# A change to a kernel

A Trainium2 kernel in raw Bass. Each change is traced through the code before it is run; then its result is given, and at the end why.

## The inputs

From the reference program:

~~~python
kernel_name = 'mk_seq_postln_d1_jaxref_r8_59e7ca'
~~~

The reference program's inputs, by name, type and shape:

~~~text
L0_attn_x: float32 [32, 256, 128]
L0_attn_W_in: float32 [512, 128]
L0_attn_conv_w: float32 [256, 1, 4]
L0_attn_conv_b: float32 [256]
L0_attn_W_x: float32 [33, 256]
L0_attn_A_log: float32 [256, 16]
L0_attn_D_param: float32 [256]
L0_attn_W_dt: float32 [256, 1]
L0_attn_b_dt: float32 [256]
L0_attn_W_out: float32 [128, 256]
L0_ffn_w1_w: float32 [512, 128]
L0_ffn_w1_s: float32 [512]
L0_ffn_w2_w: float32 [512, 128]
L0_ffn_w2_s: float32 [512]
L0_ffn_h1_w: float32 [512, 512]
L0_ffn_h1_s: float32 [512]
L0_ffn_h2_w: float32 [512, 512]
L0_ffn_h2_s: float32 [512]
L0_ffn_w3_w: float32 [128, 512]
L0_ffn_w3_s: float32 [128]
~~~

## The kernel

This version passes the check below. Parts that the changes do not touch are left out, as marked.

~~~python
from contextlib import ExitStack
import numpy as np
import concourse.bass as bass
from concourse import mybir
F32 = mybir.dt.float32
ALU = mybir.AluOpType
ACT = mybir.ActivationFunctionType
P = 128
SEQS, SEQ, DM = 32, 256, 128
DI, NS, TAPS = 256, 16, 4
NC = DI // P
HID = 512
NH = HID // P
TB = 512
NT = TB // P
PER = TB // SEQ
NB = SEQS * SEQ // TB
TILES = NS * NC
STEPS = TILES // 2
HALF = STEPS // NC
# ... lines 21 to 24 left out
P_PAIRS = 4
AHEAD = 6
LAG = 2
EPS = 1e-5
CW, CB, AL, DP, WD, BD = 0, 4, 5, 21, 22, 23
CHP = 24
def build(nc, xT, xtok, win, wx, chp, wout, w1, w2, h1, h2, w3, scales, w3s, ident_in, out):
    with ExitStack() as ctx:
        def sb(name, shape, dt=F32):
            return ctx.enter_context(nc.sbuf_tensor(name, shape, dt))
# ... lines 35 to 38 left out
        win_sb = sb("win_sb", [P, 2 * DI])
        wx_sb = sb("wx_sb", [P, NC, 2 * NS + 1])
        wdt = sb("wdt", [P, NC, P])
        wout_sb = sb("wout_sb", [P, NC, DM])
        w1_sb = sb("w1_sb", [P, HID])
        w2_sb = sb("w2_sb", [P, HID])
        h1_sb = sb("h1_sb", [P, NH, HID])
        h2_sb = sb("h2_sb", [P, NH, HID])
        w3_sb = sb("w3_sb", [P, NH, DM])
        w3s_sb = sb("w3s_sb", [P, DM])
        chp_sb = sb("chp_sb", [P, NC, CHP])
        sc_sb = sb("sc_sb", [P, 4, NH])
        negA = sb("negA", [P, NC, NS])
        ident = sb("ident", [P, P])
        diagD = sb("diagD", [P, NC, P])
        mhalf = sb("mhalf", [P, NT])
# ... lines 55 to 61 stand in the diff
        rows = sb("rows", [2 * NS, TB])
        bbc = sb("bbc", [P, NS, TB])
        cbc = sb("cbc", [P, NS, TB])
        dA = sb("dA", [P, DA_RING, TB])
        hb = sb("hb", [P, 2 * H_PAIRS, TB])
# ... lines 67 to 73 stand in the diff
        g1 = sb("g1", [P, NH, TB])
        up = g1
        relu = g1[:, NC:2 * NC, :]
        g2 = hid
        r2 = sb("r2", [P, NT, DM])
        yo = r2
        st1, mv1, ve1, rs1 = sb("st1", [P, NT, 6]), sb("mv1", [P, NT, 2]), sb("ve1", [P, NT]), sb("rs1", [P, NT])
        st2, mv2, ve2, rs2 = sb("st2", [P, NT, 6]), sb("mv2", [P, NT, 2]), sb("ve2", [P, NT]), sb("rs2", [P, NT])
        taker = sb("taker", [P, 1])
        scr = nc.dram_tensor("scr", [2, 2 * NS * TB], F32, kind="Internal").ap()
        U = [ps(f"U{i}", [P, TB]) for i in range(2)]
        X = ps("X", [P, TB])
        Y = [ps(f"Y{c}", [P, NT, P]) for c in range(NC)]
        G = [ps(f"G{i}", [P, TB]) for i in range(3)]
        s_first, s_wx, s_weights = sem("s_first"), sem("s_wx"), sem("s_weights")
        s_ready = sem("s_ready")
        s_zero, s_wdt, s_diag, s_aexp, s_aneg, s_w3s = (sem("s_zero"), sem("s_wdt"), sem("s_diag"), sem("s_aexp"),
                                                        sem("s_aneg"), sem("s_w3s"))
        s_xT, s_xtok = sem("s_xT"), sem("s_xtok")
        s_ip, s_conv0, s_tap, s_xs = sem("s_ip"), sem("s_conv0"), sem("s_tap"), sem("s_xs")
        s_z, s_zc, s_zs = sem("s_z"), sem("s_zc"), sem("s_zs")
        s_pr, s_rows, s_store = sem("s_pr"), sem("s_rows"), sem("s_store")
        s_bbc = [sem(f"s_bbc{q}") for q in range(NQ)]
        s_cbc = [sem(f"s_cbc{q}") for q in range(NQ)]
        s_dtb, s_pre, s_soft, s_dt, s_xdt = sem("s_dtb"), sem("s_pre"), sem("s_soft"), sem("s_dt"), sem("s_xdt")
        s_dA, s_u, s_h, s_p, s_y = sem("s_dA"), sem("s_u"), sem("s_h"), sem("s_p"), sem("s_y")
        s_gy, s_gt, s_gts, s_op = sem("s_gy"), sem("s_gt"), sem("s_gts"), sem("s_op")
        s_r1, s_l1, s_rs1, s_x1, s_x1t, s_x1c = (sem("s_r1"), sem("s_l1"), sem("s_rs1"), sem("s_x1"), sem("s_x1t"),
                                                 sem("s_x1c"))
        s_ga, s_sg, s_up, s_upc, s_hid = sem("s_ga"), sem("s_sg"), sem("s_up"), sem("s_upc"), sem("s_hid")
        s_h1, s_g1, s_h2, s_g2, s_w3 = sem("s_h1"), sem("s_g1"), sem("s_h2"), sem("s_g2"), sem("s_w3")
        s_r2, s_l2, s_rs2, s_yo, s_out = sem("s_r2"), sem("s_l2"), sem("s_rs2"), sem("s_yo"), sem("s_out")
        def halves(x):
            return x.rearrange("p (s t) -> p s t", s=PER)
        def flat(x):
# ... lines 109 to 133 stand in the diff
            def load_xT(b):
                sp.dma_start(xT_sb[:], xT[:, bass.ts(b, TB)]).then_inc(s_xT, 16)
            def store_rows(b, par):
                sp.wait_ge(s_rows, b + 1)
                sp.dma_start(scr[par].rearrange("(n t) -> n t", n=2 * NS), rows[:]).then_inc(s_store, 16)
            def broadcast(b, par, q):
                piece = scr[par:par + 1, q * QN * TB:(q + 1) * QN * TB]
                sp.dma_start(flat(bbc[:, q * QN:(q + 1) * QN, :]), piece.to_broadcast([P, QN * TB])).then_inc(s_bbc[q], 16)
            def broadcast_C(b, par, q):
                piece = scr[par:par + 1, (NS + q * QN) * TB:(NS + (q + 1) * QN) * TB]
                sp.dma_start(flat(cbc[:, q * QN:(q + 1) * QN, :]), piece.to_broadcast([P, QN * TB])).then_inc(s_cbc[q], 16)
            load_xT(0)
            sp.dma_start(win_sb[:], win).then_inc(s_first, 16)
            sp.dma_start(chp_sb[:], chp).then_inc(s_first, 16)
            sp.dma_start(ident[:], ident_in).then_inc(s_first, 16)
            sp.dma_start(wx_sb[:], wx.rearrange("(c p) m -> p c m", p=P)).then_inc(s_wx, 16)
            sp.dma_start(sc_sb[:], scales).then_inc(s_weights, 16)
            sp.dma_start(wout_sb[:], wout.rearrange("(c p) m -> p c m", p=P)).then_inc(s_weights, 16)
            sp.wait_ge(s_ip, 2)
            sp.wait_ge(s_z, 2)
            load_xT(1)
            store_rows(0, 0)
            sp.wait_ge(s_store, 16)
            for q in range(NQ):
                broadcast(0, 0, q)
                broadcast_C(0, 0, q)
            sp.dma_start(w1_sb[:], w1).then_inc(s_weights, 16)
            sp.dma_start(w2_sb[:], w2).then_inc(s_weights, 16)
            sp.dma_start(h1_sb[:], h1.rearrange("(c p) m -> p c m", p=P)).then_inc(s_weights, 16)
# ... lines 163 to 180 stand in the diff
                if scan and back:
                    sp.wait_ge(s_r1, F + 1)
                if front:
                    store_rows(A, 1 - par)
                    sp.wait_ge(s_store, 16 * A + 16)
                if scan:
                    sp.dma_start(xtok_sb[:], xtok[bass.ts(j, TB), :].rearrange("(t p) m -> p t m", p=P)).then_inc(s_xtok, 16)
                if front:
                    for q in range(NQ - 1):
                        sp.wait_ge(s_u, TILES * j + TILES // 2 + QN * (q + 1))
                        broadcast(A, 1 - par, q)
                        sp.wait_ge(s_p, STEPS * j + HALF + QN // 2 * (q + 1))
                        broadcast_C(A, 1 - par, q)
            rounds(sp, run)
            sp.wait_ge(s_out, 16 * NB)
        @block.gpsimd
        def _(pool):
            def add_dt(b, par):
                pool.wait_ge(s_soft, 2 * b + 2)
                nc.gpsimd.tensor_tensor(dt[:, par, :, :], relu, soft[:], ALU.add).then_inc(s_dt, 1)
            def output_term(j, v, first):
                c, n = divmod(2 * v, NS)
                if c == 0 and n % QN == 0:
                    pool.wait_ge(s_cbc[n // QN], 16 * j + 16)
                if v >= P_PAIRS or not first:
# ... lines 206 to 215 stand in the diff
                    last = nc.gpsimd.tensor_scalar(o[:, t, :], r[:, t, :], mv[:, t, 0:1], rs[:, t:t + 1],
                                                   ALU.subtract, ALU.mult)
# ... lines 218 to 235 stand in the diff
                    if v == 11 and front:
                        add_dt(A, 1 - par)
                    if scan:
                        c, n = output_term(j, v, first)
                        hs, qs = 2 * (v % H_PAIRS), 2 * (v % P_PAIRS)
                        nc.gpsimd.tensor_tensor(pb[:, qs:qs + 2, :], hb[:, hs:hs + 2, :], cbc[:, n:n + 2, :],
                                                ALU.mult).then_inc(s_p, 1)
            rounds(pool, run)
        @block.scalar
        def _(act):
            def decay(b, par, u, first):
                c, n = divmod(u, NS)
                if u % NS == 0:
                    act.wait_ge(s_dt, b + 1)
                if u >= DA_RING or not first:
                    act.wait_ge(s_h, TILES * b + u - DA_RING + 1)
                nc.scalar.activation(halves(dA[:, u % DA_RING, :])[:, :, 1:SEQ], halves(dt[:, par, c, :])[:, :, 1:SEQ],
# ... lines 253 to 259 stand in the diff
                    act.wait_ge(s_tap, 6 * b + 3 * c + 3)
# ... lines 261 to 267 stand in the diff
                nc.scalar.activation(z, z, ACT.Silu).then_inc(s_zs, 1)
            def copy_rows(b):
                act.wait_ge(s_pr, b + 1)
                if not (isinstance(b, int) and b == 0):
                    act.wait_ge(s_store, 16 * b)
# ... lines 273 to 281 stand in the diff
                act.wait_ge(s_pre, 4 * b + 4)
                nc.scalar.activation(a, a, ACT.Exp, scale=-1.0).then_inc(s_soft, 1)
                act.wait_ge(s_soft, 2 * b + 1)
# ... lines 285 to 297 stand in the diff
            copy_z(0, 0, 0)
            silu_conv(0, 0)
            copy_z(0, 0, 1)
            silu_z(0, 0)
            act.preload_act_table_set("natural_log_exp_and_others")
            copy_rows(0)
            softplus_pre(0)
            softplus_ln(0)
            for c in range(NC):
                nc.scalar.activation(negA[:, c, :], chp_sb[:, c, AL:AL + NS], ACT.Exp).then_inc(s_aexp, 1)
            act.wait_ge(s_aexp, NC)
            nc.scalar.mul(flat(negA[:]), flat(negA[:]), -1.0).then_inc(s_aneg, 1)
            act.wait_ge(s_aneg, 1)
# ... lines 311 to 319 stand in the diff
                    for u in (2 * v + AHEAD, 2 * v + AHEAD + 1):
                        if u < TILES and scan:
# ... lines 322 to 372 stand in the diff
            def taps(b, c):
                for s in range(1, TAPS):
                    k = TAPS - 1 - s
                    if s == 1:
                        dve.wait_ge(s_conv0, 2 * b + 1 + c)
# ... lines 378 to 384 stand in the diff
                dve.wait_ge(s_dt, b + 1)
                dve.wait_ge(s_xs, 2 * b + 1 + c)
                nc.vector.tensor_tensor(X[:], dt[:, par, c, :], xs[:, par, c, :], ALU.mult).then_inc(s_xdt, 1)
            def gate(b, par, c):
                dve.wait_ge(s_y, STEPS * b + HALF * (c + 1))
                dve.wait_ge(s_zs, b + 1)
                if not (isinstance(b, int) and b == 0):
                    dve.wait_ge(s_gt, 2 * b - 1 + c)
                cols = slice(c * P, (c + 1) * P)
                nc.vector.tensor_tensor(gy[:, :, cols], Y[c][:], zs[:, par, :, cols], ALU.mult).then_inc(s_gy, 1)
            def stats(r, st, mv, ve, s_r, s_l, b):
                dve.wait_ge(s_r, b + 1)
                for t in range(NT):
                    last = nc.vector.bn_stats(st[:, t, :], r[:, t, :])
                last.then_inc(s_l, 1)
                dve.wait_ge(s_l, 3 * b + 1)
                nc.vector.memset(taker[:], 0.0)
                for t in range(NT):
                    last = nc.vector.bn_aggr(mv[:, t, :], st[:, t, :])
                last.then_inc(s_l, 1)
                dve.wait_ge(s_l, 3 * b + 2)
                nc.vector.tensor_scalar(ve[:], mv[:, :, 1], EPS, None, ALU.add).then_inc(s_l, 1)
            nc.vector.memset(flat(dA[:]), 0.0).then_inc(s_zero, 1)
            dve.wait_ge(s_first, 16 * 3)
            for c in range(NC):
                taps(0, c)
            dve.wait_ge(s_wx, 16)
            for c in range(NC):
                nc.vector.tensor_copy(wdt[:, c, :], wx_sb[:, c, 2 * NS:2 * NS + 1].to_broadcast([P, P])).then_inc(s_wdt, 1)
            for c in range(NC):
# ... lines 415 to 423 stand in the diff
                        if c == 0 and n % QN == 0:
                            dve.wait_ge(s_bbc[n // QN], 16 * j + 16)
                        if n == 0:
                            dve.wait_ge(s_xdt, 2 * j + 1 + c)
                        for i in range(2):
                            if v > 0 or not first:
                                dve.wait_ge(s_h, TILES * j + 2 * v + i - 1)
                            nc.vector.tensor_tensor(U[i][:], X[:], bbc[:, n + i, :], ALU.mult).then_inc(s_u, 1)
                        if v >= H_PAIRS or not first:
                            dve.wait_ge(s_p, STEPS * j + v - H_PAIRS + 1)
                        for i in range(2):
                            u = 2 * v + i
                            dve.wait_ge(s_dA, TILES * j + u + 1)
# ... lines 437 to 468 stand in the diff
            rounds(dve, run)
# ... lines 470 to 476 stand in the diff
                                            start=(t == 0), stop=True, skip_group_check=True)
                last.then_inc(s_z, 1)
            def rows_proj(b, par):
                for c in range(NC):
                    pe.wait_ge(s_xs, 2 * b + 1 + c)
                    last = nc.tensor.matmul(BROWS[0:2 * NS, :], wx_sb[:, c, 0:2 * NS], xs[:, par, c, :],
                                            start=(c == 0), stop=(c == NC - 1))
# ... lines 484 to 490 stand in the diff
                    pe.wait_ge(s_gy, 2 * b - 1 + c)
                for t in range(NT):
                    nc.tensor.matmul(Y[c][:, t, :], tile_of(xs[:, par, c, :], t), diagD[:, c, :], start=(t == 0), stop=False,
                                     skip_group_check=True)
            def sum_pair(b, v):
                c, n = divmod(2 * v, NS)
                pe.wait_ge(s_p, STEPS * b + v + 1)
                for i in range(2):
                    for t in range(NT):
                        last = nc.tensor.matmul(Y[c][:, t, :], tile_of(pb[:, 2 * (v % P_PAIRS) + i, :], t), ident[:],
                                                is_transpose=True, start=False, stop=(n + i == NS - 1),
                                                skip_group_check=True)
                last.then_inc(s_y, 1)
            def turn(b, c):
                pe.wait_ge(s_gy, 2 * b + 1 + c)
                for t in range(NT):
                    last = nc.tensor.transpose(tile_of(BTURN[c], t), gy[:, t, c * P:(c + 1) * P], ident[:])
                last.then_inc(s_gt, 1)
            def hidden(to, w, m, x, s_x, s_done, b):
# ... lines 510 to 607 stand in the diff
                    if v == 7 and back:
                        pe.wait_ge(s_upc, 4 * F + 1)
                        gate_proj(F, 2)
                        pe.wait_ge(s_sg, 4 * F + 2)
# ... lines 612 to 635 stand in the diff
                        hidden(BH1[2], h1_sb, 2, hid, s_hid, s_h1, F)
# ... lines 637 to 657 stand in the diff
           L0_ffn_h1_w, L0_ffn_h1_s, L0_ffn_h2_w, L0_ffn_h2_s, L0_ffn_w3_w, L0_ffn_w3_s):
    import concourse.bacc as _bacc
    from concourse.bass_utils import run_bass_kernel_spmd as _run
    def arr(a):
        return np.asarray(a)
    def chan(a, k):
        return arr(a).reshape(NC, P, k).transpose(1, 0, 2)
    x = arr(L0_attn_x).reshape(SEQS * SEQ, DM)
    chp = np.concatenate([chan(L0_attn_conv_w, TAPS), chan(L0_attn_conv_b, 1), chan(L0_attn_A_log, NS),
                          chan(L0_attn_D_param, 1), chan(L0_attn_W_dt, 1), chan(L0_attn_b_dt, 1)], axis=2)
    scales = np.stack([arr(s).reshape(NH, P).T for s in (L0_ffn_w1_s, L0_ffn_w2_s, L0_ffn_h1_s, L0_ffn_h2_s)], axis=1)
    ins = {
        "xT": x.T, "xtok": x, "win": arr(L0_attn_W_in).T, "wx": arr(L0_attn_W_x).T, "chp": chp,
        "wout": arr(L0_attn_W_out).T, "w1": arr(L0_ffn_w1_w).T, "w2": arr(L0_ffn_w2_w).T,
        "h1": arr(L0_ffn_h1_w).T, "h2": arr(L0_ffn_h2_w).T, "w3": arr(L0_ffn_w3_w).T, "scales": scales,
        "w3s": arr(L0_ffn_w3_s).reshape(1, DM), "ident_in": np.eye(P, dtype=np.float32),
# ... lines 674 to 676 left out
    for name, a in ins.items():
        arrays[f"{name}_d"] = np.ascontiguousarray(a)
        args[name] = nc.dram_tensor(f"{name}_d", list(a.shape), mybir.dt.from_np(arrays[f"{name}_d"].dtype),
                                    kind="ExternalInput").ap()
    args["out"] = nc.dram_tensor("out_d", [SEQS * SEQ, DM], F32, kind="ExternalOutput").ap()
    build(nc, **args)
    r = _run(nc, [arrays], core_ids=[0])
    return r.results[0]["out_d"].reshape(SEQS, SEQ, DM)
~~~

## The check

Each version is built for the chip and then run in the instruction-level simulator with its race detector on. The run must end, and the outputs must be finite and agree with the reference within bounds. A version can fail by a data race, a semaphore race, a deadlock, NaN or inf, wrong values, a read of memory that it has not written, or a refusal by the build. The simulator fills memory that was never written with NaN and refuses most reads of bytes that still belong to an earlier tile.

## Change 1, to the kernel above

~~~diff
--- before.py
+++ after.py
@@ -55,7 +55,6 @@
         xT_sb = sb("xT_sb", [P, TB])
         xtok_sb = sb("xtok_sb", [P, NT, DM])
         conv = sb("conv", [P, NC, TB])
-        soft = conv
         xs = sb("xs", [P, 2, NC, TB])
         zs = sb("zs", [P, 2, NT, DI])
         dt = sb("dt", [P, 2, NC, TB])
@@ -67,7 +66,8 @@
         pb = sb("pb", [P, 2 * P_PAIRS, TB])
         gy = sb("gy", [P, NT, DI])
         gT = sb("gT", [P, NC, TB])
-        r1 = sb("r1", [P, NT, DM])
+        soft = gT
+        r1 = sb("r1", [P, 2, NT, DM])
         x1 = r1
         x1T = sb("x1T", [P, TB])
         hid = sb("hid", [P, NH, TB])
@@ -109,25 +109,30 @@
             return x.rearrange("p a b -> p (a b)")
         def tile_of(x, t):
             return x[:, t * P:(t + 1) * P]
-        BIN = (G[0], G[2])
-        BZ = (G[1], G[2])
-        BROWS, BDT = G[2], G[1]
-        BTURN = (G[1], G[0])
-        BOUT, BX1, BW3 = G[0], G[0], G[1]
-        BGATE = (G[1], G[2], G[0], G[1])
-        BUP = (G[0], G[1], G[2], G[0])
-        BH1 = (G[0], G[2], G[1], G[0])
-        BH2 = (G[2], G[1], G[2], G[1])
+        YB = [flat(Y[c][:]) for c in range(NC)]
+        G0, G1, G2 = G[0][:], G[1][:], G[2][:]
+        BIN_EARLY = (G0, G1)
+        BIN = (YB[0], YB[0])
+        BZ = (G2, G2)
+        BROWS, BDT = G1, G2
+        BTURN = YB
+        BOUT, BX1, BW3 = YB[1], YB[1], G0
+        BGATE = (G2, G1, YB[1], G2)
+        BUP = (YB[1], G2, G1, G0)
+        BH1 = (G0, G1, G2, G0)
+        BH2 = (G1, G2, G0, G1)
+        def bank_in(b, c):
+            return BIN_EARLY[c] if isinstance(b, int) and b < 2 else BIN[c]
         def rounds(eng, run):
-            run(0, 0, True, True, False, False)
-            run(1, 1, True, True, True, False)
+            run(0, 0, True, True, True, False, False)
+            run(1, 1, True, True, True, True, False)
             with eng.Fori(0, (NB - 4) // 2) as i:
-                run(i * 2 + 2, 0, True, True, True, True)
-                run(i * 2 + 3, 1, True, True, True, True)
-            run(NB - 2, 0, True, True, True, True)
-            run(NB - 1, 1, True, False, True, True)
-            run(NB, 0, False, False, True, True)
-            run(NB + 1, 1, False, False, False, True)
+                run(i * 2 + 2, 0, True, True, True, True, True)
+                run(i * 2 + 3, 1, True, True, True, True, True)
+            run(NB - 2, 0, True, False, True, True, True)
+            run(NB - 1, 1, True, False, False, True, True)
+            run(NB, 0, False, False, False, True, True)
+            run(NB + 1, 1, False, False, False, False, True)
         block = ctx.enter_context(nc.Block())
         @block.sync
         def _(sp):
@@ -163,18 +168,18 @@
             sp.dma_start(h2_sb[:], h2.rearrange("(c p) m -> p c m", p=P)).then_inc(s_weights, 16)
             sp.dma_start(w3_sb[:], w3.rearrange("(c p) m -> p c m", p=P)).then_inc(s_weights, 16)
             sp.dma_start(w3s_sb[:], w3s.to_broadcast([P, DM])).then_inc(s_weights, 16)
-            def run(j, par, scan, front, back, tail):
+            def run(j, par, scan, intake, front, back, tail):
                 first = isinstance(j, int) and j == 0
-                F, A, T = j - 1, j + 1, j - 2
+                I, A, F, T = j + 2, j + 1, j - 1, j - 2
                 if scan and not first:
                     sp.wait_ge(s_u, TILES * j)
                     broadcast(j, par, NQ - 1)
                     sp.wait_ge(s_p, STEPS * j)
                     broadcast_C(j, par, NQ - 1)
-                if front and not (isinstance(j, int) and j + 2 >= NB):
+                if intake:
                     sp.wait_ge(s_ip, 2 * A + 2)
                     sp.wait_ge(s_z, 2 * A + 2)
-                    load_xT(j + 2)
+                    load_xT(I)
                 if tail:
                     sp.wait_ge(s_yo, T + 1)
                     sp.dma_start(out[bass.ts(T, TB), :].rearrange("(t p) m -> p t m", p=P), yo[:]).then_inc(s_out, 16)
@@ -206,10 +211,9 @@
                     pool.wait_ge(s_y, STEPS * j + v - P_PAIRS + 1)
                 pool.wait_ge(s_h, TILES * j + 2 * v + 2)
                 return c, n
-            def rsqrt(ve, rs, s_l, s_rs, b):
+            def normalise(o, r, mv, ve, rs, s_l, s_rs, s_o, b):
                 pool.wait_ge(s_l, 3 * b + 3)
                 nc.gpsimd.tensor_tensor(rs[:], ve[:], mhalf[:], ALU.pow).then_inc(s_rs, 1)
-            def normalise(o, r, mv, rs, s_rs, s_o, b):
                 pool.wait_ge(s_rs, b + 1)
                 pool.sem_inc(s_ready, 1)
                 for t in range(NT):
@@ -218,18 +222,16 @@
                 last.then_inc(s_o, 1)
             nc.gpsimd.memset(mhalf[:], -0.5).then_inc(s_zero, 1)
             add_dt(0, 0)
-            def run(j, par, scan, front, back, tail):
+            def run(j, par, scan, intake, front, back, tail):
                 first = isinstance(j, int) and j == 0
-                F, A, T = j - 1, j + 1, j - 2
+                I, A, F, T = j + 2, j + 1, j - 1, j - 2
                 for v in range(STEPS):
-                    if v == 5 and tail:
-                        rsqrt(ve2, rs2, s_l2, s_rs2, T)
-                        normalise(yo, r2, mv2, rs2, s_rs2, s_yo, T)
-                    if v == 6 and back:
-                        rsqrt(ve1, rs1, s_l1, s_rs1, F)
-                        normalise(x1, r1, mv1, rs1, s_rs1, s_x1, F)
-                    if v in (7, 8) and back:
-                        for m in range(2 * (v - 7), 2 * (v - 7) + 2):
+                    if v == 4 and back:
+                        normalise(x1[:, 1 - par, :, :], r1[:, 1 - par, :, :], mv1, ve1, rs1, s_l1, s_rs1, s_x1, F)
+                    if v == 6 and tail:
+                        normalise(yo, r2, mv2, ve2, rs2, s_l2, s_rs2, s_yo, T)
+                    if v == 8 and back:
+                        for m in range(NH):
                             pool.wait_ge(s_sg, 4 * F + 1 + m)
                             pool.wait_ge(s_upc, 4 * F + 1 + m)
                             nc.gpsimd.tensor_tensor(hid[:, m, :], hid[:, m, :], up[:, m, :], ALU.mult).then_inc(s_hid, 1)
@@ -253,7 +255,7 @@
                                      ACT.Exp, scale=negA[:, c, n:n + 1]).then_inc(s_dA, 1)
             def conv_first(b, c):
                 act.wait_ge(s_ip, 2 * b + 1 + c)
-                nc.scalar.activation(conv[:, c, :], BIN[c][:], ACT.Identity, bias=chp_sb[:, c, CB:CB + 1],
+                nc.scalar.activation(conv[:, c, :], bank_in(b, c), ACT.Identity, bias=chp_sb[:, c, CB:CB + 1],
                                      scale=chp_sb[:, c, CW + TAPS - 1:CW + TAPS]).then_inc(s_conv0, 1)
             def silu_conv(b, par):
                 for c in range(NC):
@@ -261,7 +263,7 @@
                     nc.scalar.activation(xs[:, par, c, :], conv[:, c, :], ACT.Silu).then_inc(s_xs, 1)
             def copy_z(b, par, i):
                 act.wait_ge(s_z, 2 * b + 1 + i)
-                nc.scalar.activation(flat(zs[:, par, 2 * i:2 * i + 2, :]), BZ[i][:], ACT.Copy).then_inc(s_zc, 1)
+                nc.scalar.activation(flat(zs[:, par, 2 * i:2 * i + 2, :]), BZ[i], ACT.Copy).then_inc(s_zc, 1)
             def silu_z(b, par):
                 act.wait_ge(s_zc, 2 * b + 2)
                 z = flat(zs[:, par, :, :])
@@ -273,9 +275,11 @@
                 nc.scalar.activation(rows[:], BROWS[0:2 * NS, :], ACT.Copy).then_inc(s_rows, 1)
             def softplus_pre(b):
                 act.wait_ge(s_dtb, b + 1)
+                if not (isinstance(b, int) and b < 2):
+                    act.wait_ge(s_op, b - 1)
                 for c in range(NC):
                     for f, o in ((ACT.Abs, soft), (ACT.Relu, relu)):
-                        nc.scalar.activation(o[:, c, :], BDT[:], f, bias=chp_sb[:, c, BD:BD + 1],
+                        nc.scalar.activation(o[:, c, :], BDT, f, bias=chp_sb[:, c, BD:BD + 1],
                                              scale=chp_sb[:, c, WD:WD + 1]).then_inc(s_pre, 1)
             def softplus_ln(b):
                 a = flat(soft[:])
@@ -285,13 +289,15 @@
                 nc.scalar.activation(a, a, ACT.Ln, bias=1.0).then_inc(s_soft, 1)
             def copy_turned(b, c):
                 act.wait_ge(s_gt, 2 * b + 1 + c)
+                if c == 0 and not (isinstance(b, int) and b == NB - 1):
+                    act.wait_ge(s_dt, b + 2)
                 if not (isinstance(b, int) and b == 0):
                     act.wait_ge(s_op, b)
-                nc.scalar.activation(gT[:, c, :], BTURN[c][:], ACT.Copy).then_inc(s_gts, 1)
+                nc.scalar.activation(gT[:, c, :], BTURN[c], ACT.Copy).then_inc(s_gts, 1)
             def gelu(o, kind, banks, s_in, s_done, b, ms):
                 for m in ms:
                     act.wait_ge(s_in, 4 * b + 1 + m)
-                    nc.scalar.activation(o[:, m, :], banks[m][:], ACT.Gelu, scale=sc_sb[:, kind, m:m + 1]).then_inc(s_done, 1)
+                    nc.scalar.activation(o[:, m, :], banks[m], ACT.Gelu, scale=sc_sb[:, kind, m:m + 1]).then_inc(s_done, 1)
             act.wait_ge(s_first, 16 * 3)
             for c in range(NC):
                 conv_first(0, c)
@@ -311,9 +317,9 @@
             act.wait_ge(s_zero, 2)
             for u in range(AHEAD):
                 decay(0, 0, u, True)
-            def run(j, par, scan, front, back, tail):
+            def run(j, par, scan, intake, front, back, tail):
                 first = isinstance(j, int) and j == 0
-                F, A, T = j - 1, j + 1, j - 2
+                I, A, F, T = j + 2, j + 1, j - 1, j - 2
                 if isinstance(j, int) and j == 1:
                     act.wait_ge(s_weights, 16 * 8)
                 for v in range(STEPS):
@@ -322,51 +328,55 @@
                             decay(j, par, u, first)
                         if u >= TILES and front:
                             decay(A, 1 - par, u - TILES, False)
-                    if v == 0 and front:
-                        conv_first(A, 0)
-                    if v == 2 and tail:
+                    if v == 0 and first:
+                        conv_first(1, 0)
+                    if v == 1 and tail:
+                        gelu(g2, 3, BH2, s_h2, s_g2, T, (0, 1))
+                    if v == 2 and back:
+                        copy_turned(F, 1)
+                    if v == 2 and first:
+                        conv_first(1, 1)
+                    if v == 3 and front:
+                        copy_z(A, 1 - par, 0)
+                    if v == 4 and tail:
                         gelu(g2, 3, BH2, s_h2, s_g2, T, (2, 3))
-                    if v == 3 and front:
-                        conv_first(A, 1)
-                    if v == 3 and back:
-                        copy_turned(F, 1)
                     if v == 5 and front:
-                        copy_z(A, 1 - par, 0)
                         copy_z(A, 1 - par, 1)
                     if v == 6:
                         if back:
                             act.wait_ge(s_x1t, F + 1)
-                            nc.scalar.activation(x1T[:], BX1[:], ACT.Copy).then_inc(s_x1c, 1)
+                            nc.scalar.activation(x1T[:], BX1, ACT.Copy).then_inc(s_x1c, 1)
                         if front:
                             silu_conv(A, 1 - par)
                         for m in range(NH) if back else ():
                             act.wait_ge(s_ga, 4 * F + 1 + m)
-                            nc.scalar.activation(hid[:, m, :], BGATE[m][:], ACT.Silu,
+                            nc.scalar.activation(hid[:, m, :], BGATE[m], ACT.Silu,
                                                  scale=sc_sb[:, 0, m:m + 1]).then_inc(s_sg, 1)
                             act.wait_ge(s_up, 4 * F + 1 + m)
-                            nc.scalar.activation(up[:, m, :], BUP[m][:], ACT.Copy,
+                            nc.scalar.activation(up[:, m, :], BUP[m], ACT.Copy,
                                                  scale=sc_sb[:, 1, m:m + 1]).then_inc(s_upc, 1)
                         if front:
                             silu_z(A, 1 - par)
                             act.preload_act_table_set("natural_log_exp_and_others")
-                    if v == 8 and front:
+                    if v == 9 and front:
                         copy_rows(A)
-                    if v == 9 and front:
                         if back:
                             act.wait_ge(s_hid, 4 * F + 4)
                         softplus_pre(A)
                     if v == 10 and front:
                         softplus_ln(A)
-                    if v == 11 and back:
+                    if v == 11 and scan:
+                        copy_turned(j, 0)
+                    if v == 11 and intake:
+                        conv_first(I, 0)
+                    if v == 12 and back:
                         gelu(g1, 2, BH1, s_h1, s_g1, F, (0, 1))
-                    if v == 13 and back:
+                    if v == 13 and intake:
+                        conv_first(I, 1)
+                    if v == 14 and back:
                         if front:
                             act.wait_ge(s_dt, A + 1)
                         gelu(g1, 2, BH1, s_h1, s_g1, F, (2, 3))
-                    if v == 13 and scan:
-                        copy_turned(j, 0)
-                    if v == 15 and back:
-                        gelu(g2, 3, BH2, s_h2, s_g2, F, (0, 1))
             rounds(act, run)
         @block.vector
         def _(dve):
@@ -378,7 +388,7 @@
                     else:
                         dve.wait_ge(s_tap, 6 * b + 3 * c + s - 1)
                     acc = halves(conv[:, c, :])[:, :, s:SEQ]
-                    nc.vector.scalar_tensor_tensor(out=acc, in0=halves(BIN[c][:])[:, :, 0:SEQ - s],
+                    nc.vector.scalar_tensor_tensor(out=acc, in0=halves(bank_in(b, c))[:, :, 0:SEQ - s],
                                                    scalar=chp_sb[:, c, CW + k:CW + k + 1], in1=acc,
                                                    op0=ALU.mult, op1=ALU.add).then_inc(s_tap, 1)
             def mult_xdt(b, par, c):
@@ -415,9 +425,9 @@
                 nc.vector.tensor_scalar(diagD[:, c, :], ident[:], chp_sb[:, c, DP:DP + 1], None,
                                         ALU.mult).then_inc(s_diag, 1)
             mult_xdt(0, 0, 0)
-            def run(j, par, scan, front, back, tail):
+            def run(j, par, scan, intake, front, back, tail):
                 first = isinstance(j, int) and j == 0
-                F, A, T = j - 1, j + 1, j - 2
+                I, A, F, T = j + 2, j + 1, j - 1, j - 2
                 for v in range(STEPS):
                     c, n = divmod(2 * v, NS)
                     if scan:
@@ -437,32 +447,37 @@
                             dve.wait_ge(s_u, TILES * j + u + 1)
                             nc.vector.tensor_tensor_scan(hb[:, 2 * (v % H_PAIRS) + i, :], dA[:, u % DA_RING, :], U[i][:],
                                                          0.0, ALU.mult, ALU.add).then_inc(s_h, 1)
-                    if v == 1 and front:
-                        taps(A, 0)
+                    if v == 1 and first:
+                        taps(1, 0)
+                    if v == 1 and back:
+                        gate(F, 1 - par, 1)
                     if v == 1 and isinstance(j, int) and j == 1:
                         dve.wait_ge(s_weights, 16 * 8)
                         nc.vector.tensor_tensor(w3_sb[:], w3_sb[:], w3s_sb[:].unsqueeze(1).to_broadcast([P, NH, DM]),
                                                 ALU.mult).then_inc(s_w3s, 1)
-                    if v == 2 and back:
-                        gate(F, 1 - par, 1)
-                    if v == 3 and front:
-                        taps(A, 1)
-                    if v == 4 and tail:
+                    if v == 3 and first:
+                        taps(1, 1)
+                    if v == 3 and back:
+                        rF = r1[:, 1 - par, :, :]
+                        dve.wait_ge(s_op, F + 1)
+                        dve.wait_ge(s_xtok, 16 * F + 16)
+                        nc.vector.tensor_tensor(flat(rF), BOUT, flat(xtok_sb[:]), ALU.add).then_inc(s_r1, 1)
+                        stats(rF, st1, mv1, ve1, s_r1, s_l1, F)
+                    if v == 5 and tail:
                         dve.wait_ge(s_w3, T + 1)
                         if not (isinstance(T, int) and T == 0):
                             dve.wait_ge(s_out, 16 * T)
-                        nc.vector.tensor_tensor(flat(r2[:]), BW3[:], flat(x1[:]), ALU.add).then_inc(s_r2, 1)
+                        nc.vector.tensor_tensor(flat(r2[:]), BW3, flat(x1[:, par, :, :]), ALU.add).then_inc(s_r2, 1)
                         stats(r2, st2, mv2, ve2, s_r2, s_l2, T)
-                    if v == 5 and back:
-                        dve.wait_ge(s_op, F + 1)
-                        dve.wait_ge(s_xtok, 16 * F + 16)
-                        nc.vector.tensor_tensor(flat(r1[:]), BOUT[:], flat(xtok_sb[:]), ALU.add).then_inc(s_r1, 1)
-                        stats(r1, st1, mv1, ve1, s_r1, s_l1, F)
                     if v == HALF - 1 and scan:
                         dve.wait_ge(s_u, TILES * j + NS)
                         mult_xdt(j, par, 1)
-                    if v == 10 and scan:
+                    if v == 9 and scan:
                         gate(j, par, 0)
+                    if v == 11 and intake:
+                        taps(I, 0)
+                    if v == 13 and intake:
+                        taps(I, 1)
                     if v == STEPS - 1 and front:
                         dve.wait_ge(s_u, TILES * A)
                         mult_xdt(A, 1 - par, 0)
@@ -470,7 +485,7 @@
         @block.tensor
         def _(pe):
             def in_proj(b, c):
-                nc.tensor.matmul(BIN[c][:], win_sb[:, c * P:(c + 1) * P], xT_sb[:], start=True, stop=True).then_inc(s_ip, 1)
+                nc.tensor.matmul(bank_in(b, c), win_sb[:, c * P:(c + 1) * P], xT_sb[:], start=True, stop=True).then_inc(s_ip, 1)
             def z_proj(b, i):
                 for t in range(2):
                     last = nc.tensor.matmul(BZ[i][:, t * DI:(t + 1) * DI], tile_of(xT_sb, 2 * i + t), win_sb[:, DI:2 * DI],
@@ -484,7 +499,7 @@
                 last.then_inc(s_pr, 1)
             def dt_proj(b, par):
                 for c in range(NC):
-                    last = nc.tensor.matmul(BDT[:], wdt[:, c, :], xs[:, par, c, :], start=(c == 0), stop=(c == NC - 1))
+                    last = nc.tensor.matmul(BDT, wdt[:, c, :], xs[:, par, c, :], start=(c == 0), stop=(c == NC - 1))
                 last.then_inc(s_dtb, 1)
             def start_sum(b, par, c):
                 if not (isinstance(b, int) and b == 0):
@@ -510,98 +525,104 @@
                 for k in range(NH):
                     if m == 0:
                         pe.wait_ge(s_x, 4 * b + 1 + k)
-                    last = nc.tensor.matmul(to[:], w[:, k, m * P:(m + 1) * P], x[:, k, :], start=(k == 0), stop=(k == NH - 1))
+                    last = nc.tensor.matmul(to, w[:, k, m * P:(m + 1) * P], x[:, k, :], start=(k == 0), stop=(k == NH - 1))
                 last.then_inc(s_done, 1)
             def gate_proj(b, m):
-                nc.tensor.matmul(BGATE[m][:], w1_sb[:, m * P:(m + 1) * P], x1T[:], start=True, stop=True).then_inc(s_ga, 1)
+                nc.tensor.matmul(BGATE[m], w1_sb[:, m * P:(m + 1) * P], x1T[:], start=True, stop=True).then_inc(s_ga, 1)
             def up_proj(b, m):
-                nc.tensor.matmul(BUP[m][:], w2_sb[:, m * P:(m + 1) * P], x1T[:], start=True, stop=True).then_inc(s_up, 1)
+                nc.tensor.matmul(BUP[m], w2_sb[:, m * P:(m + 1) * P], x1T[:], start=True, stop=True).then_inc(s_up, 1)
+            def down(b):
+                pe.wait_ge(s_w3s, 1)
+                pe.wait_ge(s_g2, 4 * b + 4)
+                for k in range(NH):
+                    for t in range(NT):
+                        last = nc.tensor.matmul(tile_of(BW3, t), tile_of(g2[:, k, :], t), w3_sb[:, k, :],
+                                                start=(k == 0 and t == 0), stop=(k == NH - 1), skip_group_check=True)
+                last.then_inc(s_w3, 1)
+            def out_proj(b):
+                pe.wait_ge(s_gts, 2 * b + 2)
+                for t in range(NT):
+                    for c in range(NC):
+                        last = nc.tensor.matmul(tile_of(BOUT, t), tile_of(gT[:, c, :], t), wout_sb[:, c, :],
+                                                start=(t == 0 and c == 0), stop=(c == NC - 1), skip_group_check=True)
+                last.then_inc(s_op, 1)
+            def turn_x1(b, par):
+                pe.wait_ge(s_x1, b + 1)
+                for t in range(NT):
+                    last = nc.tensor.transpose(tile_of(BX1, t), x1[:, par, t, :], ident[:])
+                last.then_inc(s_x1t, 1)
             pe.wait_ge(s_first, 16 * 3)
             pe.wait_ge(s_xT, 16)
             for c in range(NC):
                 in_proj(0, c)
             z_proj(0, 0)
-            pe.wait_ge(s_tap, 6)
+            pe.wait_ge(s_zc, 1)
             z_proj(0, 1)
             pe.wait_ge(s_wx, 16)
             pe.wait_ge(s_wdt, NC)
+            pe.wait_ge(s_tap, 6)
+            rows_proj(0, 0)
             pe.wait_ge(s_zc, 2)
-            rows_proj(0, 0)
             dt_proj(0, 0)
             pe.wait_ge(s_diag, NC)
-            def run(j, par, scan, front, back, tail):
+            def run(j, par, scan, intake, front, back, tail):
                 first = isinstance(j, int) and j == 0
-                F, A, T = j - 1, j + 1, j - 2
+                I, A, F, T = j + 2, j + 1, j - 1, j - 2
                 if isinstance(j, int) and j == 1:
                     pe.wait_ge(s_weights, 16 * 8)
                 for v in range(STEPS):
                     if v < LAG and back:
                         sum_pair(F, STEPS - LAG + v)
-                    if v in (LAG, HALF + LAG) and scan:
-                        start_sum(j, par, (v - LAG) // HALF)
+                    if v == LAG and scan:
+                        if back and front:
+                            pe.wait_ge(s_tap, 6 * A + 6)
+                        elif back:
+                            pe.wait_ge(s_gts, 2 * F + 1)
+                        start_sum(j, par, 0)
+                    if v == HALF + LAG and scan:
+                        if back:
+                            pe.wait_ge(s_sg, 4 * F + 3)
+                        start_sum(j, par, 1)
                     if v >= LAG and scan:
                         sum_pair(j, v - LAG)
-                    if v == 0 and front:
-                        pe.wait_ge(s_xT, 16 * A + 16)
-                        if back and not (isinstance(j, int) and j == 1):
-                            pe.wait_ge(s_g1, 4 * F)
-                        in_proj(A, 0)
+                    if v == 0 and first:
+                        pe.wait_ge(s_xT, 16 * 2)
+                        in_proj(1, 0)
                     if v == 0 and tail:
-                        pe.wait_ge(s_g2, 4 * T + 1)
+                        hidden(BH2[1], h2_sb, 1, g1, s_g1, s_h2, T)
+                    if v == 1 and tail:
                         hidden(BH2[2], h2_sb, 2, g1, s_g1, s_h2, T)
-                    if v == 1 and tail:
-                        pe.wait_ge(s_g2, 4 * T + 2)
-                        hidden(BH2[3], h2_sb, 3, g1, s_g1, s_h2, T)
+                    if v == 1 and first:
+                        pe.wait_ge(s_rows, 1)
+                        in_proj(1, 1)
+                    if v == 2 and back:
+                        turn(F, 1)
                     if v == 2 and front:
                         if tail:
-                            pe.wait_ge(s_g2, 4 * T + 3)
-                        else:
-                            pe.wait_ge(s_rows, j + 1)
-                        in_proj(A, 1)
-                    if v == 3 and back:
-                        if front:
-                            pe.wait_ge(s_tap, 6 * A + 3)
-                        turn(F, 1)
-                    if v == 3 and tail:
-                        pe.wait_ge(s_w3s, 1)
-                        pe.wait_ge(s_g2, 4 * T + 4)
-                        for k in range(NH):
-                            for t in range(NT):
-                                last = nc.tensor.matmul(tile_of(BW3, t), tile_of(g2[:, k, :], t), w3_sb[:, k, :],
-                                                        start=(k == 0 and t == 0), stop=(k == NH - 1), skip_group_check=True)
-                        last.then_inc(s_w3, 1)
-                    if v == 4 and back:
-                        pe.wait_ge(s_gts, 2 * F + 2)
-                        for t in range(NT):
-                            for c in range(NC):
-                                last = nc.tensor.matmul(tile_of(BOUT, t), tile_of(gT[:, c, :], t), wout_sb[:, c, :],
-                                                        start=(t == 0 and c == 0), stop=(c == NC - 1), skip_group_check=True)
-                        last.then_inc(s_op, 1)
-                    if v == 4 and front:
-                        if tail:
-                            pe.wait_ge(s_r2, T + 1)
-                        elif back:
-                            pe.wait_ge(s_gts, 2 * F + 1)
+                            pe.wait_ge(s_g2, 4 * T + 2)
                         else:
                             pe.wait_ge(s_pre, 4 * j + 4)
                         z_proj(A, 0)
-                    if v == 5 and front:
-                        pe.wait_ge(s_tap, 6 * A + 6)
+                    if v == 3 and back:
+                        out_proj(F)
+                    if v == 3 and tail:
+                        pe.wait_ge(s_g2, 4 * T + 1)
+                        hidden(BH2[3], h2_sb, 3, g1, s_g1, s_h2, T)
+                    if v == 4 and front:
+                        pe.wait_ge(s_zc, 2 * A + 1)
                         z_proj(A, 1)
+                    if v == 4 and tail:
+                        down(T)
+                    if v == 5 and back:
+                        turn_x1(F, 1 - par)
                     if v == 6 and back:
-                        pe.wait_ge(s_x1, F + 1)
-                        for t in range(NT):
-                            last = nc.tensor.transpose(tile_of(BX1, t), x1[:, t, :], ident[:])
-                        last.then_inc(s_x1t, 1)
+                        pe.wait_ge(s_x1c, F + 1)
                         if front:
-                            pe.wait_ge(s_zc, 2 * A + 1)
-                        elif tail:
-                            pe.wait_ge(s_r2, T + 1)
-                        pe.wait_ge(s_x1c, F + 1)
+                            pe.wait_ge(s_zc, 2 * A + 2)
                         gate_proj(F, 0)
                         up_proj(F, 0)
-                        if front:
-                            pe.wait_ge(s_zc, 2 * A + 2)
+                        if not tail:
+                            pe.wait_ge(s_rows, j + 1)
                         gate_proj(F, 1)
                         pe.wait_ge(s_sg, 4 * F + 1)
                         up_proj(F, 1)
@@ -612,24 +633,33 @@
                         up_proj(F, 2)
                         pe.wait_ge(s_upc, 4 * F + 2)
                         gate_proj(F, 3)
-                        pe.wait_ge(s_sg, 4 * F + 3)
+                        if tail:
+                            pe.wait_ge(s_r2, T + 1)
                         up_proj(F, 3)
                     if v == 8 and front:
                         if back:
                             pe.wait_ge(s_upc, 4 * F + 3)
                         else:
-                            pe.wait_ge(s_zc, 2 * A + 2)
+                            pe.wait_ge(s_tap, 6 * A + 6)
                         rows_proj(A, 1 - par)
                         if back:
                             pe.wait_ge(s_sg, 4 * F + 4)
+                        else:
+                            pe.wait_ge(s_zc, 2 * A + 2)
                         dt_proj(A, 1 - par)
                     if v == 9 and back:
                         pe.wait_ge(s_upc, 4 * F + 4)
                         hidden(BH1[0], h1_sb, 0, hid, s_hid, s_h1, F)
+                    if v == 10 and scan:
+                        turn(j, 0)
                     if v == 10 and back:
                         if front:
                             pe.wait_ge(s_rows, A + 1)
                         hidden(BH1[1], h1_sb, 1, hid, s_hid, s_h1, F)
+                    if v == 11 and intake:
+                        pe.wait_ge(s_xT, 16 * I + 16)
+                        pe.wait_ge(s_gts, 2 * j + 1)
+                        in_proj(I, 0)
                     if v == 11 and back:
                         if front:
                             pe.wait_ge(s_pre, 4 * A + 4)
@@ -637,21 +667,11 @@
                     if v == 12 and back:
                         pe.wait_ge(s_g1, 4 * F + 1)
                         hidden(BH1[3], h1_sb, 3, hid, s_hid, s_h1, F)
-                    if v == 13 and scan:
-                        if back:
-                            pe.wait_ge(s_g1, 4 * F + 3)
-                        else:
-                            pe.wait_ge(s_pre, 4 * A + 4)
-                        turn(j, 0)
-                    if v == 13 and back:
-                        pe.wait_ge(s_g1, 4 * F + 2)
+                    if v == 13 and intake:
+                        pe.wait_ge(s_tap, 6 * I + 3)
+                        in_proj(I, 1)
+                    if v == 14 and back:
                         hidden(BH2[0], h2_sb, 0, g1, s_g1, s_h2, F)
-                    if v == 14 and back:
-                        if scan:
-                            pe.wait_ge(s_gts, 2 * j + 1)
-                        else:
-                            pe.wait_ge(s_g1, 4 * F + 3)
-                        hidden(BH2[1], h2_sb, 1, g1, s_g1, s_h2, F)
             rounds(pe, run)
 def kernel(L0_attn_x, L0_attn_W_in, L0_attn_conv_w, L0_attn_conv_b, L0_attn_W_x, L0_attn_A_log, L0_attn_D_param,
            L0_attn_W_dt, L0_attn_b_dt, L0_attn_W_out, L0_ffn_w1_w, L0_ffn_w1_s, L0_ffn_w2_w, L0_ffn_w2_s,
~~~

### Trace

1. Hunks in order.
- `soft` leaves `conv` and aliases `gT`. `r1`/`x1` grow to two parities.
- Banks are renamed. `BIN` is Y0 for both chunks (G0, G1 for batches 0 and 1), and `BZ` is G2 twice. `BTURN` is Y0/Y1, and `BOUT`, `BX1` are Y1. `BW3` is G0, and the FFN lists cover G0, G1, G2 and Y1.
- `rounds` gains `intake`, with I=j+2.
- SP: `load_xT(I)` sits under `intake`.
- Pool: normalise moves to v=4 and v=6, all hid products to v=8.
- Act: new waits on `s_op` and `s_dt`, and reordered steps.
- Vector: gates at v=1 and 9, r1 at v=3, r2 at v=5, taps of I at 11 and 13.
- PE: helpers `down`, `out_proj`, `turn_x1`, and reordered waits.

2. Space. `r1` adds 2048 bytes per partition. In order: weights, constants and `mhalf` 29336; `xT_sb` to `dt` 32768; `rows` 2048; `bbc` and `cbc` 65536; `pb` 16384; `gy`, `gT`, `r1`, `x1T`, `hid` 22528; `g1` 8192; `r2` 2048; statistics and `taker` 324. This is 179164. `DA_RING` and `H_PAIRS` are left out. At 8 and 4, `dA` and `hb` add 32768, for 211932 against about 212,800 (about 208 KiB usable, the Trainium skill's SBUF page). The margin is about 900 bytes. The indexing `u % DA_RING` continues across 32 tiles with AHEAD 6, so 8 is the natural ring. The values are inferred, so a small risk stays.

3. Does intake supply every batch once? NB=16. Batch 0 is in the prologue, and batch 1 in run 0 by `in_proj(1, 0)` and `in_proj(1, 1)`. Runs 0..13 take in 2..15. Run 14 has intake False and front True; it uses A=15, taken in by run 13. `bank_in(2, c)` in run 0 gives Y0, and a loop expression gives Y0 too, so PE, Act and Vector agree. SP in run 0 waits `s_ip` 4 and `s_z` 4, then loads batch 2. In run 1 it waits 6 and 6: `in_proj(2)` was run 0, `z_proj(2)` is run 1 at v=2 and 4. No early overwrite of `xT_sb`.

4. Prologue banks. Batch 0 goes to G0, G1; z to G2, with `s_zc` 1 before the second half. `rows_proj` reuses G1 after `s_tap` 6, `dt_proj` G2 after `s_zc` 2. In run 0, `in_proj(1,0)` reuses G0 after `s_tap` 6, and `in_proj(1,1)` reuses G1 after `s_rows` 1. `z_proj(1,0)` waits `s_pre` 4. `rows_proj(1)` waits `s_tap` 12, which also frees G0, and `dt_proj(1)` waits `s_zc` 4. Closed.

5. Y0 through run j. `sum_pair(j,7)` at v=9 completes `s_y` 16j+8; `gate(j,0)` reads; `turn(j,0)` waits `s_gy` 2j+1; `copy_turned` reads. `in_proj(I,0)` waits `s_gts` 2j+1. `in_proj(I,1)` waits `s_tap` 6I+3, the last reader of chunk 0. Next run, `start_sum` waits `s_tap` 6A+6, where A is that I. Run 15 waits `s_gts` 2F+1 instead, since run 14 had no intake. Act and Vector both read Y0, but each tap follows `s_conv0`, so they do not collide.

6. Y1. Gate, then turn (`s_gy`), then `out_proj` (`s_gts` 2F+2), then the r1 add, then `turn_x1` (`s_x1`, downstream of r1), then `up_proj(F,0)` (`s_x1c`), then `gate_proj(F,2)` (`s_upc` 4F+1). `start_sum(j,1)` at v=10 waits `s_sg` 4F+3, exactly the m=2 reader. Closed.

7. G banks in a middle run. BH2[0] waits all four `s_g1` of its batch, so every BH1 bank is read by then. BH2[1] in G2 is released to `z_proj` by `s_g2` 4T+2, BH2[0] in G1 to BH2[3] by 4T+1, and BH2[2] in G0 to `down` by 4T+4. `gate_proj(F,0)` in G2 waits `s_zc` 2A+2; without front, `down` has already waited 4T+4. Run 1 has no tail: G1 is guarded by `s_rows` 2 and G0 by run 0's `s_tap` 12. Then up1 in G2 waits `s_sg` 4F+1, up2 in G1 `s_sg` 4F+2, gate3 in G2 `s_upc` 4F+2, up3 in G0 `s_r2`. Rows in G1 wait `s_upc` 4F+3, dt in G2 `s_sg` 4F+4, BH1[0] `s_upc` 4F+4, BH1[1] `s_rows`, BH1[2] `s_pre`, BH1[3] `s_g1` 4F+1. No gap.

8. Can `soft` overwrite `gT` too soon? `softplus_pre(A)` waits `s_op` A-1 = F+1, so `out_proj(F)` is complete. For A=1 `gT` is unused. The reverse: `copy_turned(j,0)` waits `s_dt` j+2, reached by `add_dt(A)`. Chunk 1 is copied next run by the same engine after that wait. For b=15 there is no later softplus. Both directions close.

9. `conv`: `conv_first(I,0)` at v=11 follows `silu_conv(A)` at v=6 on ScalarE, and `copy_rows(A)` at v=9 has by then waited for `s_pr` A+1, which `rows_proj(A)` raises after its waits on `s_xs`. `zs`: does `copy_z(A)` overwrite what `gate(F,1)` reads, same parity? PE's `turn(F,1)` waits `s_gy` 2F+2 before `z_proj(A,0)`, and Act waits that projection's `s_z`. Closed.

10. `r1`/`x1`: F has parity 1-par, T has par. `flat(x1[:, par, :, :])` at v=5 reads T while F sits in the other half. Run 17 has par 1 and T=15, correct. The half rewritten at v=3 was last read by Vector at v=5 of the run before.

11. `g1` and `hid`: `up` at v=6 follows Act's wait on `s_h2` 4T+4. `relu` waits `s_hid` 4F+4, and gelu into its half waits `s_dt` A+1. `hid` is rewritten only after `s_ga`, which PE raises after `down(T)`. Closed.

12. Deadlock, early chain: PE v=2 turn, Act v=2 copy, PE v=3 out_proj, Vector v=3, Pool v=4, PE v=5, Act v=6. Tail: Act v=1, PE v=3, Act v=4, PE v=4, Vector v=5, Pool v=6. Act v=6 takes gate and up products from PE v=6 and 7, whose `s_p` waits reach only Pool v=5. All point forward.

13. Deadlock, late chain: PE v=8, Act v=9 (needs Pool v=8), Act v=10, Pool v=11 `add_dt`, Act v=11 copy, PE v=11 in_proj, Act v=11 conv, Vector v=11 taps, PE v=13, Act v=13, Vector v=13. Does Pool v=11 depend on Act v=11? Pool v=10 needs `s_h` 32j+22, hence decay u=21, issued at Act v=7. No cycle. Vector v=9 gate needs PE v=9's `sum_pair`, which precedes `hidden` there. PE v=14 waits Act v=14, which needs PE v=12. Closed.

14. Waits count up in issue order: `s_gy`, `s_gt`, `s_gts` go (j,0), (j,1), (j+1,0), and `s_ip`, `s_tap` go by batch. Each has one incrementing engine.

15. Forecast: every moved bank and alias meets a wait. The riskiest new access is softplus writing through `gT`, closed by `act.wait_ge(s_op, b - 1)` and `act.wait_ge(s_dt, b + 2)`. What remains is the inferred ring sizes with a thin space margin. A pass is expected.

Verdict before the run: it passes the check (chance of passing: 88 in 100).

### Result

The version failed with a data race.

~~~text
PsumBankConflict: PSUM bank conflict (core 0): PE WRITE(G1) and the earlier Activation READ(G1) both use PSUM bank 6, partitions 0-31, and nothing orders them: the earlier instruction is Activation instruction #124 and engine PE is only synchronized with Activation instructions through #123.
Prior Instruction I-1239 : ACT Activation wait:S[s_h1]>=2 out=[dt.float32@g1_set+512:[[2048, 128], [1, 512]]] in=[dt.float32@G1_set:[[512, 128], [1, 512]], 0, dt.float32@sc_sb_set+9:[[16, 128], [1, 1]], 0] func=ActivationFunctionType.Gelu  update:S[s_g1]++1
Current Instruction I-4204 :  PE Matmult wait:S[s_g1]>=1 out=[dt.float32@G1_set:[[512, 128], [1, 512]]] in=[dt.float32@g1_set:[[2048, 128], [1, 512]], dt.float32@h2_sb_set:[[2048, 128], [1, 128]]] start_tensor_calc=True stop_tensor_calc=False tile_size=(128, 128) tile_position=(0, 0) 
~~~

## Trying a fix

PE's write of G1 met Activation #124's unfinished read of G1. That read is the batch 0 gelu of `BH1[1]` into `g1[:, 1, :]`; it waits `s_h1` 2 and raises `s_g1` to 2. The PE matmul is k=0 of `hidden(BH2[0], ...)` in run 1: it carries only `s_g1` 1, the gelu of m=0. The waits for 2, 3 and 4 precede k=1, 2 and 3, too late for a bank already started. `BH1[1]` and `BH2[0]` both became G1, while the old `pe.wait_ge(s_g1, 4 * F + 2)` was dropped. Step 7 counted all four waits as preceding the first write. A repair that keeps the new banks must order that write after the second gelu; restoring the wait before the call does so. The other printed bank changes have their waits before the first matmul.

~~~diff
--- before.py
+++ after.py
@@ -672,4 +672,5 @@
                         in_proj(I, 1)
                     if v == 14 and back:
+                        pe.wait_ge(s_g1, 4 * F + 2)
                         hidden(BH2[0], h2_sb, 0, g1, s_g1, s_h2, F)
             rounds(pe, run)
~~~

Count 4F+2 covers both Activation reads in v=12, including G1's last one, before any matmul of `BH2[0]`. The same call already needs 4F+4 by k=3, and Activation's v=12 gelus need only PE's v=9 and v=10 products, so no cycle is added and no space is used. `BH2[1]` and `BH2[2]` follow the full count. The risk left is a later fault hidden by this early stop, such as an unordered access in the loop or the closing runs. Chance of passing: 85 in 100.

The patched version passed the check.

The pass bears out the cause and the one-line cure. It shows nothing of a chip, where the patched version was not run. `BH2[0]` gives up only its early k=0 start. A wider first wait inside `hidden` would also serve, but would delay `BH1[0]`. "unfinished read" overstates the message, which says "nothing orders them". "need only PE's v=9 and v=10 products" omits ScalarE's v=11 steps, which wait for PE's v=10 turn and v=11 projection.

## Why change 1 failed

A wait inside an accumulation loop protects a bank only if it stands before the `start=True` matmul. In `hidden`, `pe.wait_ge(s_x, 4 * b + 1 + k)` stands inside the k loop. Before the change the two lists shared G2 here, and the wait in the old v=13 block protected it. A chip is exposed too: the Trainium skill's PSUM page says a TensorE write and a ScalarE read of one bank and quadrant at once raise `PSUM_COLLISION` and mostly give the reader wrong data.

The trace in hindsight. Step 7 went wrong: "BH2[0] waits all four `s_g1` of its batch, so every BH1 bank is read by then". Expanding the k loop in `hidden` beside the gelu over `BH1` would have shown the write between the first and second waits. The removed `pe.wait_ge(s_g1, 4 * F + 2)` was a second pointer, and the trace never listed what the deleted v=13 block had guarded.

Step 7's "No gap" and step 15's "every moved bank and alias meets a wait" fall with it. The claim does hold for writes after the whole call, such as BH2[1] in the next run.

Step 13 notes that PE v=14 waits on Act v=14, which is true only of the later k iterations. PE's other waits before the first write do not help: `hidden(BH1[3], ...)` comes after a wait for 4F+1, and `s_tap` 6I+3 rests on Act's v=11 work, before the v=12 gelus. The patched version adds the missing order and keeps the new bank lists.

To carry over. When PSUM banks are reassigned and a helper waits inside its accumulation loop, check which wait precedes the first `start=True` matmul, since the waits up to that point must cover the last reader of the bank. For each wait in a removed block, check whether the new bank map still needs that order and, if so, what gives it.
